# A change to a kernel

A Trainium2 kernel in raw Bass. Each change is traced through the code before it is run; then its result is given, and at the end why.

## The inputs

From the reference program:

~~~python
kernel_name = 'mk_adj_preln_d4_adj_r2_a3d23a'
~~~

The reference program's inputs, by name, type and shape:

~~~text
x: float32 [1354, 256]
adj: float32 [1354, 1354]
L0_gnn_W_sa: float32 [256, 256]
L0_gnn_a_sa: float32 [1, 512]
L0_gnn_W_gcnb: float32 [256, 256]
L0_gnn_b_gcnb: float32 [256]
L0_gnn_Wa: float32 [1, 512]
L0_gnn_ba: float32 [1]
L0_gnn_Wb: float32 [1, 512]
L0_gnn_bb: float32 [1]
L1_gnn_W: float32 [4, 64, 64]
L1_gnn_V: float32 [4, 2, 64, 1]
L1_gnn_enc_bn_gamma: float32 [256]
L1_gnn_enc_bn_beta: float32 [256]
L1_gnn_enc_mlp_W: float32 [256, 256]
L1_gnn_enc_mlp_b: float32 [256]
L1_gnn_enc_mlp_bn_gamma: float32 [256]
L1_gnn_enc_mlp_bn_beta: float32 [256]
L1_gnn_dec_mlp_W: float32 [256, 256]
L1_gnn_dec_mlp_b: float32 [256]
L1_gnn_dec_mlp_bn_gamma: float32 [256]
L1_gnn_dec_mlp_bn_beta: float32 [256]
L2_gnn_W: float32 [256, 256]
L2_gnn_b: float32 [256]
L3_gnn_weight: float32 [256, 256]
L3_gnn_bias: float32 [256]
~~~

## The kernel

This version passes the check below. Parts that the changes do not touch are left out, as marked.

~~~python
from contextlib import ExitStack
import concourse.bass as bass
from concourse import mybir
F32 = mybir.dt.float32
F16 = mybir.dt.float16
ALU = mybir.AluOpType
ACT = mybir.ActivationFunctionType
AX_X = mybir.AxisListType.X
ds = bass.ds
P = 128
LN_EPS = 1e-5
BN_EPS = 1e-6
L0_EPS = 1e-5
ADJ_EPS = 1e-8
NORM_EPS = 1e-8
def gnn_stack(nc, x_in, adj_t, weights, blocks, cols, rows, out):
    N = out.shape[0]
    D = out.shape[1]
    T = -(-N // P)
    NP = T * P
    W = adj_t.shape[1]
    NC = 3
    C = W // NC
    LAST = N - (T - 1) * P
    F = D // P
    H = 4
    DH = D // H
    RING = 4
    assert F == 2 and C * NC == W and C <= 512 and W >= N
    (W_SA, W_SA_T, MLP_E, MLP_D, W_L2, W_L3) = range(6)
    (W_BD, W_BD_T) = range(2)
    (E_G, E_B, EM_B, EM_G, EM_BB, DM_B, DM_G, DM_BB) = range(8)
    R_GCNB, R_L2B, R_L3B, R_BA = 0, D, 2 * D, 3 * D
    NR = 3 * D + 2
    with ExitStack() as ctx:
        def sb(name, width, dt=F32):
            return ctx.enter_context(nc.sbuf_tensor("sb_" + name, [P, width], dt))
        def sem(name):
            return ctx.enter_context(nc.semaphore(name))
# ... lines 40 to 58 left out
        DG = D + 2
# ... lines 60 to 90 left out
        ps = ctx.enter_context(nc.psum_tensor("ps", [P, 8, 512], F32))
# ... lines 92 to 97 left out
        TR = -(-T // 2)
        NCONST = 11
        spill = nc.dram_tensor("spill", [2 * T * P, W], F32, kind="Internal").ap()
        def fm(a, width=NP):
            return a[:, :].rearrange("p (f n) -> p f n", f=F)
        def chunks(a, f=0, width=NP):
            return a[:, f * width:f * width + W].rearrange("p (c n) -> p c n", c=NC)
# ... lines 105 to 129 left out
        tile_arg, tile_tanh, tile_exp, tile_masked, tile_used, tile_summed = (
            sem("tile_arg"), sem("tile_tanh"), sem("tile_exp"), sem("tile_masked"), sem("tile_used"), sem("tile_summed"))
# ... lines 132 to 148 left out
        X_CUTS = (0, 4, 8, T)
        CD = 4
# ... lines 151 to 153 left out
        HALVES = ((0, CD), (CD, T))
# ... lines 155 to 159 left out
        num_copied, elu_relu, elu_exp, aff_act, aff_dve, ncol_ready = (
            sem("num_copied"), sem("elu_relu"), sem("elu_exp"), sem("aff_act"), sem("aff_dve"), sem("ncol_ready"))
        MISC = ([("frow", hd, c) for hd in range(H) for c in range(NC)]
                + [(k, pr, c) for pr in range(2) for k, n in (("sums", 2), ("spread", NC)) for c in range(n)])
        ER = -(-T // 4)
        SR = DH + 1
        ST = 512 // SR
        N0, NE, ND, N3 = T, H * T, 2 * T, T
        B0, BE, BD, B3 = 0, N0, N0 + NE, N0 + NE + ND
        def node_block(a, f, q):
            return a[:, :].rearrange("p (t d) -> p t d", d=D)[:, 4 * q:min(4 * q + 4, T), f * P:(f + 1) * P]
        def bank_block(bank, q):
            k = min(4, T - 4 * q)
            return ps[:, bank, 0:k * P].rearrange("p (t d) -> p t d", d=P)
        def by_node(dst, bank, k):
            for c0, c1_, nu in ((0, ER - 1, 4), (ER - 1, ER, T - 4 * (ER - 1))):
                yield (dst[:, 4 * c0:4 * (c1_ - 1) + nu].rearrange("p (c u) -> p c u", u=nu),
                       ps[:, bank, 0:4 * 96].rearrange("p (u c r) -> p c u r", u=4, c=3)[:, c0:c1_, 0:nu, k])
        block = ctx.enter_context(nc.Block())
        @block.sync
        def _(sp):
            for k in range(3):
                a, b = X_CUTS[k], X_CUTS[k + 1]
                sp.dma_start(x[:, a * D:b * D].rearrange("p (t d) -> p t d", d=D),
                             x_in[a * P:b * P, :].rearrange("(t p) d -> p t d", p=P)).then_inc(x_ld[k], 16)
            def load_w(dst, src, s):
                sp.dma_start(dst.rearrange("p (f n) -> p f n", f=F),
                             src.rearrange("(f p) n -> p f n", p=P)).then_inc(s, 16)
            load_w(a2, cols["a2"], w0_loaded)
            load_w(wt[:, W_SA_T * F * D:(W_SA_T + 1) * F * D], weights[W_SA_T], w0_loaded)
# ... lines 190 to 238 left out
        def _(pool):
            own = [0]
            def link(ins):
                own[0] += 1
                ins.then_inc(pool_own, 1)
                pool.wait_ge(pool_own, own[0])
            link(pool.memset(ident[:, :], 0.0))
            link(pool.memset(epsv[:, :], ADJ_EPS))
            pool.affine_select(out=ident[:, :], in_=ident[:, :], compare_op=ALU.not_equal, fill=1.0, base=0,
                               pattern=[[-1, P]], channel_multiplier=1).then_inc(consts, 1)
            pool.affine_select(out=epsv[:, T - 1:T], in_=epsv[:, T - 1:T], compare_op=ALU.is_ge, fill=0.0,
                               base=LAST - 1, pattern=[[0, 1]], channel_multiplier=-1).then_inc(consts, 1)
            pool.memset(ones[:, :], 1.0).then_inc(consts, 1)
            pool.memset(ones16[:, :], 1.0).then_inc(consts, 1)
# ... lines 253 to 259 left out
            def norm_power(layer):
                for k, (a, b) in enumerate(HALVES):
                    pool.wait_ge(lnvar, 2 * layer + k + 1)
                    link(pool.tensor_tensor(rstd[:, a:b], lnt[:, 4 * T + a:4 * T + b], mhalf[:, a:b], ALU.pow))
                    pool.tensor_tensor(nmr[:, a:b], lnt[:, 5 * T + a:5 * T + b], rstd[:, a:b], ALU.mult)\
                        .then_inc(lnpow, 1)
            def batch_power(k, blocks_=range(F)):
                for f in blocks_:
                    pool.wait_ge(bn_var, F * k + f + 1)
                    pool.tensor_tensor(bnv[:, f:f + 1], bnv[:, f:f + 1], mhalf[:, 0:1], ALU.pow).then_inc(bn_pow, 1)
            def node_values(j, base):
                pool.wait_ge(tile_used, base + j - 1)
                pool.tensor_copy(vs[:, ds((j % 2) * D, D)], h[:, ds(j * D, D)]).then_inc(vs_ready, 1)
            def sum_weights(j, base, before):
                pool.wait_ge(tile_masked, base + j + 1)
                pool.wait_ge(tile_summed, before + j)
                pool.tensor_tensor(s_acc[:, 0:W], s_acc[:, 0:W], ring[:, ds(((base + j) % RING) * W, W)],
                                   ALU.add).then_inc(tile_summed, 1)
            norm_power(0)
# ... lines 279 to 281 left out
            def sum_adjacency(j):
                pool.tensor_tensor(d_acc[:, 0:W], d_acc[:, 0:W], at[:, ds(j * W, W)],
                                   ALU.add).then_inc(tile_summed, 1)
                pool.wait_ge(tile_summed, j + 1)
# ... lines 286 to 308 left out
            def pair_values(pr, j):
                pool.tensor_copy(vs[:, ds(((pr * T + j) % 2) * P, P)],
                                 h[:, ds(j * D + pr * P, P)]).then_inc(vs_ready, 1)
# ... lines 312 to 337 left out
        def _(act):
            act.preload_act_table(ACT.Exp)
            act.wait_ge(consts, NCONST)
            def norm_apply(layer, halves=(0, 1), split=False):
                for k in halves:
                    a, b = HALVES[k]
                    act.wait_ge(lnpow, 2 * layer + k + 1)
                    for t in range(a, b):
                        act.activation(h[:, t * D:(t + 1) * D], x[:, t * D:(t + 1) * D], ACT.Relu,
                                       bias=nmr[:, t:t + 1], scale=rstd[:, t:t + 1]).then_inc(h_done, 1)
                    if split:
                        act.wait_ge(h_done, T * layer + b)
                        act.activation(h_hi[:, a * D:b * D], h[:, a * D:b * D], ACT.Copy).then_inc(h16_hi, 1)
            def copy_aggregate(done, count, dst):
                act.wait_ge(done, count)
                act.activation(chunks(dst), ps[:, 0:NC, 0:C], ACT.Copy).then_inc(agg_copied, 1)
# ... lines 354 to 361 left out
            def score_exp(j):
                act.wait_ge(tile_arg, j + 1)
                act.wait_ge(r3_copied, 8)
                act.activation(ring[:, ds((j % RING) * W, W)], tt[:, ds((j % 2) * W, W)], ACT.Exp,
                               bias=srt[:, ds(j, 1)], scale=-1.0).then_inc(tile_exp, 1)
# ... lines 367 to 385 left out
            norm_apply(1)
            def tanh(base, m, head_of, node_of):
                act.activation(tt[:, ds((m % 3) * W, W)], frow[:, ds(head_of(m) * W, W)], ACT.Tanh,
                               bias=f2[:, ds(head_of(m) * T + node_of(m), 1)], scale=0.5).then_inc(tile_tanh, 1)
            def exp(base, m):
                act.wait_ge(tile_tanh, base - BE + m + 1)
                act.wait_ge(tile_used, base + m - RING + 1)
                act.wait_ge(ring_saved, BE + NE if base == BD else base + m - RING + 1)
                act.wait_ge(f2_copied, 2 * H)
                act.activation(ring[:, ds(((base + m) % RING) * W, W)], tt[:, ds((m % 3) * W, W)], ACT.Exp,
                               scale=0.5).then_inc(tile_exp, 1)
            def tiles(base, a, b, head_of, node_of):
                with act.Fori(a, b) as m:
                    act.wait_ge(tile_exp, base + m - 1)
                    if base == BE:
                        act.wait_ge(frow_ready, NC * ((m + 1) // T) + NC)
                    act.wait_ge(f2_copied, 2 * H)
                    tanh(base, m + 1, head_of, node_of)
                    exp(base, m)
            def batch_affine(k, dst, src):
                act.wait_ge(bn_cols, F * k + 1)
                act.activation(chunks(dst), src, ACT.Identity, bias=bnv[:, 2 * F:2 * F + 1],
                               scale=bnv[:, F:F + 1]).then_inc(aff_act, 1)
            def elu_exp_part(n, f, nbias, ready, count):
                e = frow[:, 2 * f * W:(2 * f + 1) * W]
                act.wait_ge(ready, count)
                act.activation(e.rearrange("p (c n) -> p c n", c=NC), ps[:, f * NC:(f + 1) * NC, 0:C], ACT.Relu,
                               bias=nbias, scale=-1.0).then_inc(elu_relu, 1)
                act.wait_ge(elu_relu, n + 1)
                act.activation(e, e, ACT.Exp, scale=-1.0).then_inc(elu_exp, 1)
# ... lines 416 to 436 left out
            SPLIT = T + 6
# ... lines 438 to 468 left out
        def _(dve):
            own = [0]
            def link(ins):
                own[0] += 1
                ins.then_inc(dve_own, 1)
                dve.wait_ge(dve_own, own[0])
            def note(ins):
                own[0] += 1
                ins.then_inc(dve_own, 1)
            def row_stats(t):
                dve.bn_stats(stats[:, ds(t * 6, 6)], x[:, ds(t * D, D)]).then_inc(stats_done, 1)
            def norm_half(layer, half):
                a, b = HALVES[half]
                dve.wait_ge(stats_done, T * layer + b)
                s = stats[:, :].rearrange("p (t k) -> p k t", k=6)[:, :, a:b]
                total, diff, m2, d2, var, nmean = (lnt[:, k * T + a:k * T + b] for k in range(6))
                note(dve.tensor_tensor(total, s[:, 1], s[:, 4], ALU.add))
                note(dve.tensor_tensor(diff, s[:, 1], s[:, 4], ALU.subtract))
                link(dve.tensor_tensor(m2, s[:, 2], s[:, 5], ALU.add))
                note(dve.tensor_tensor(d2, diff, diff, ALU.mult))
                note(dve.tensor_scalar(nmean, total, -0.5, None, ALU.mult))
                link(dve.tensor_scalar(m2, m2, 1.0 / D, LN_EPS, ALU.mult, ALU.add))
                dve.scalar_tensor_tensor(var, d2, 0.25, m2, ALU.mult, ALU.add).then_inc(lnvar, 1)
            def round_stats(layer, r):
                for t in range(2 * r, min(2 * r + 2, T)):
                    row_stats(t)
                    for half, (a, b) in enumerate(HALVES):
                        if t == b - 1:
                            norm_half(layer, half)
            def copy_transposes(batch, dst):
                for r in range(TR):
                    dve.wait_ge(tr_done, batch * TR + r + 1)
                    k = min(2, T - 2 * r) * P
                    dve.tensor_copy(fm(dst)[:, :, 2 * r * P:2 * r * P + k],
                                    ps[:, 6 + r % 2, 0:F * 2 * P].rearrange("p (f n) -> p f n", f=F)[:, :, 0:k])\
                       .then_inc(tr_copied, 1)
            def copy_aggregate(done, count, dst):
                dve.wait_ge(done, count)
                dve.tensor_copy(chunks(dst, 1), ps[:, NC:2 * NC, 0:C]).then_inc(agg_copied, 1)
            def copy_rows(n, bank):
                dve.wait_ge(rows_mm, n)
                for a, b, w in ((0, 32 * (ER - 1), 512), (32 * (ER - 1), 96, NP - 512 * (ER - 1))):
                    dve.tensor_copy(row_buf[a:b, 0:w], ps[a:b, bank, 0:w]).then_inc(rows_copied, 1)
            def on_diagonal(values, done):
                for j in range(T):
                    d = at[:, j * W + j * P:j * W + min((j + 1) * P, W)]
                    dve.scalar_tensor_tensor(d, ident[:, 0:d.shape[1]], values[:, j:j + 1], d, ALU.mult,
                                             ALU.add).then_inc(done, 1)
# ... lines 517 to 522 left out
            def cast(j):
                dve.wait_ge(adj_ld[j], 16)
                dve.tensor_copy(at[:, j * W:(j + 1) * W], landing[j]).then_inc(cast_dve, 1)
            def low_parts(layer):
                for k, (a, b) in enumerate(HALVES):
                    dve.wait_ge(h16_hi, 2 * layer + k + 1)
                    dve.tensor_tensor(h_lo[:, a * D:b * D], h[:, a * D:b * D], h_hi[:, a * D:b * D],
                                      ALU.subtract).then_inc(h16_done, 1)
# ... lines 531 to 560 left out
            def score_arg(j):
                dve.scalar_tensor_tensor(tt[:, ds((j % 2) * W, W)], frow[:, 0:W], sr99[:, ds(j, 1)],
                                         frow[:, W:2 * W], ALU.add, ALU.max).then_inc(tile_arg, 1)
            def mask(n, j):
                dve.wait_ge(tile_exp, n + 1)
                w = ring[:, ds((n % RING) * W, W)]
                dve.tensor_tensor(w, w, at[:, ds(j * W, W)], ALU.mult).then_inc(tile_masked, 1)
# ... lines 568 to 594 left out
            def l0_mix(r):
                dve.wait_ge(np_mm, r + 1)
                for u in range(min(2, T - 2 * r)):
                    t = 2 * r + u
                    dve.scalar_tensor_tensor(e_pair[r % 2][:, u * D:(u + 1) * D], ps[:, r % 4, u * D:(u + 1) * D],
                                             ca[:, t:t + 1], xb[:, t * D:(t + 1) * D], ALU.mult, ALU.add)\
                       .then_inc(np_mixed, 1)
            def degrees():
                link(dve.tensor_scalar(dmax, ps[:, 7, 384:384 + T], 1.0, None, ALU.max))
                link(dve.reciprocal(dinv, dmax))
                note(dve.tensor_scalar(deg1, dmax, 1.0, None, ALU.add))
                link(dve.tensor_scalar(ndeg1, dmax, -1.0, -1.0, ALU.mult, ALU.add))
                dve.sem_inc(dinv_ready, 1)
# ... lines 608 to 639 left out
            def misc(*name):
                u = MISC.index(name)
                dve.wait_ge(misc_mm, u + 1)
                return 6 + u % 2
            def copy_frow(hd):
                for c in range(NC):
                    b = misc("frow", hd, c)
                    a = hd * W + c * C
                    dve.tensor_copy(frow[:, a:a + C], ps[:, b, 0:C]).then_inc(frow_ready, 1)
                    dve.wait_ge(frow_ready, NC * hd + c + 1)
                    dve.sem_inc(misc_read, 1)
# ... lines 651 to 656 left out
            def masks(first, j0, j1):
                with dve.Fori(j0, j1) as j:
                    mask(first + j, j)
            def copy_head(hd):
                b, pr = hd % 2, hd // 2
                mine, other = b * DH, (1 - b) * DH
                banks = ps[:, b * NC:(b + 1) * NC, 0:C]
                dve.wait_ge(tile_used, BE + (hd + 1) * T)
                dve.tensor_scalar(chunks(rinv, pr)[mine:mine + DH], banks[other:other + DH], 0.25, None,
                                  ALU.max).then_inc(head_copied, 1)
                if hd < H - 1:
                    dve.tensor_copy(chunks(ga, pr)[mine:mine + DH], banks[mine:mine + DH]).then_inc(head_copied, 1)
            def invert(pr):
                for k in range(2):
                    b = misc("sums", pr, k)
                    n = min(ST, T - k * ST)
                    link(dve.reciprocal(rcol[:, 2 * k * ST:2 * (k * ST + n)].rearrange("p (t s) -> p t s", s=2),
                                        ps[:, b, 0:n * SR].rearrange("p (t r) -> p t r", r=SR)[:, :, 0:SR:DH]))
                    dve.sem_inc(misc_read, 1)
                dve.tensor_copy(rbc.rearrange("p (k d) -> p k d", d=DH),
                                rcol[:, :].unsqueeze(2).to_broadcast([P, 2 * T, DH])).then_inc(rbc_ready, 1)
            def normalise(pr, chunks_=range(NC)):
                for c in chunks_:
                    b = misc("spread", pr, c)
                    w = min(4 * P, W - c * 4 * P)
                    a = pr * NP + c * 4 * P
                    note(dve.tensor_copy(rinv[:, a:a + w], ps[:, b, 0:w]))
                    dve.tensor_tensor(ga[:, a:a + w], ga[:, a:a + w], ps[:, b, 0:w], ALU.mult)\
                       .then_inc(norm_ready, 1)
                    dve.wait_ge(norm_ready, NC * pr + c + 1)
                    dve.sem_inc(misc_read, 1)
            for hd in range(H):
# ... lines 689 to 694 left out
                if hd == 2:
                    masks(first, 3, T - 1)
                    invert(0)
                    masks(first, T - 1, T)
                elif hd == 3:
                    masks(first, 3, 6)
                    normalise(0, range(2))
                    masks(first, 6, T - 1)
                    normalise(0, range(2, NC))
                    masks(first, T - 1, T)
                else:
                    masks(first, 3, T)
            def batch_stats(k, f, src, gamma, beta):
                for c in range(NC):
                    last = dve.bn_stats(bnst[:, (f * NC + c) * 6:(f * NC + c + 1) * 6], src(c, min(C, N - c * C)))
                    (link if c == NC - 1 else note)(last)
                link(dve.bn_aggr(bnag[:, f * 2:(f + 1) * 2], bnst[:, f * NC * 6:(f + 1) * NC * 6]))
                mean, var = bnag[:, 2 * f:2 * f + 1], bnag[:, 2 * f + 1:2 * f + 2]
                rs_, a, b = (bnv[:, i * F + f:i * F + f + 1] for i in range(3))
                dve.tensor_scalar(rs_, var, BN_EPS, None, ALU.add).then_inc(bn_var, 1)
                dve.wait_ge(bn_pow, F * k + f + 1)
                link(dve.tensor_tensor(a, rs_, col(gamma, f), ALU.mult))
                link(dve.tensor_tensor(b, mean, a, ALU.mult))
                dve.tensor_tensor(b, col(beta, f), b, ALU.subtract).then_inc(bn_cols, 1)
            def batch_affine(k, dst, src):
                dve.wait_ge(bn_cols, F * k + 2)
                dve.tensor_scalar(chunks(dst, 1), src, bnv[:, F + 1:F + 2], bnv[:, 2 * F + 1:2 * F + 2],
                                  ALU.mult, ALU.add).then_inc(aff_dve, 1)
            def elu(n, f, which, residual, dst, done):
                e = frow[:, 2 * f * W:(2 * f + 1) * W].rearrange("p (c n) -> p c n", c=NC)
                v = ps[:, f * NC:(f + 1) * NC, 0:C]
                dve.wait_ge(elu_exp, n + 1)
                if residual is None:
                    dve.scalar_tensor_tensor(chunks(dst, f), e, -1.0, v, ALU.add, ALU.max).then_inc(done, 1)
                    return
                link(dve.scalar_tensor_tensor(chunks(dst, f), e, ncol[:, (2 * which + 1) * F + f:(2 * which + 1) * F + f + 1],
                                              v, ALU.add, ALU.max))
                dve.scalar_tensor_tensor(dst[:, f * NP:f * NP + W], dst[:, f * NP:f * NP + W],
                                         col((EM_B, DM_B)[which], f), residual[:, f * NP:f * NP + W],
                                         ALU.add, ALU.add).then_inc(done, 1)
            def col(i, f):
                return colv[:, f * 8 + i:f * 8 + i + 1]
            def in_ga(f):
                return lambda c, n: ga[:, f * NP + c * C:f * NP + c * C + n]
            def projected_stats(f):
                dve.wait_ge(proj_mm, f + 1)
                batch_stats(0, f, lambda c, n: ps[:, f * NC + c, 0:n], E_G, E_B)
            projected_stats(0)
            copy_head(H - 1)
            invert(1)
            dve.wait_ge(num_copied, 1)
            normalise(1)
            projected_stats(1)
            batch_affine(0, gb, ps[:, NC:2 * NC, 0:C])
            masks(BD, 0, 3)
            dve.wait_ge(aff_dve, 1)
            dve.wait_ge(aff_act, 1)
            for f in range(F):
                elu(f, f, 0, gb, ga, mlp_sum)
                dve.wait_ge(mlp_sum, f + 1)
                batch_stats(1, f, in_ga(f), EM_G, EM_BB)
            batch_affine(1, ht, chunks(ga, 1))
            def average(q):
                dve.wait_ge(tile_used, BD + T * (q + 1))
                dve.tensor_tensor(chunks(ga, q), ps[:, q * NC:(q + 1) * NC, 0:C], chunks(rinv, q),
                                  ALU.mult).then_inc(norm_dec, 1)
            masks(BD, 3, T)
            for q in range(ER):
                dve.wait_ge(emb_mm, ER + q + 1)
                dve.tensor_copy(node_block(h, 1, q), bank_block(6 + (ER + q) % 2, q)).then_inc(emb_dve, 1)
            masks(BD + T, 0, 3)
            average(0)
            masks(BD + T, 3, 7)
            elu(F, 0, 0, None, gb, dec_ready)
            masks(BD + T, 7, T)
            dve.wait_ge(tile_masked, BD + ND)
            on_diagonal(deg1, diag_added)
            average(1)
            elu(F + 1, 1, 0, None, gb, dec_ready)
            dve.wait_ge(dec_ready, F)
            for f in range(F):
                elu(2 * F + f, f, 1, gb, ga, mlp_sum)
                dve.wait_ge(mlp_sum, F + f + 1)
                batch_stats(2, f, in_ga(f), DM_G, DM_BB)
            batch_affine(2, ht, chunks(ga, 1))
            for r in range(TR):
                dve.wait_ge(tr_done, 2 * TR + r + 1)
                a, b = 2 * r * D, min(2 * r + 2, T) * D
                dve.tensor_tensor(x[:, a:b], x[:, a:b], ps[:, 6 + r % 2, 0:b - a], ALU.add).then_inc(tr_copied, 1)
                if r:
                    dve.wait_ge(tr_copied, 2 * TR + r)
                    round_stats(2, r - 1)
            dve.wait_ge(tr_copied, 3 * TR)
            round_stats(2, TR - 1)
            low_parts(1)
            copy_aggregate(agg_done, 2, ga)
            def l2_scale(r):
                dve.wait_ge(np_mm, TR + r + 1)
                for u in range(min(2, T - 2 * r)):
                    dve.scalar_tensor_tensor(e_pair[r % 2][:, u * D:(u + 1) * D], ps[:, r % 4, u * D:(u + 1) * D],
                                             dinv[:, 2 * r + u:2 * r + u + 1], rowv[:, R_L2B:R_L2B + D], ALU.mult,
                                             ALU.add).then_inc(np_mixed, 1)
            l2_scale(0)
            for r in range(TR):
                if r:
                    dve.wait_ge(np_done, TR + r)
                if r + 1 < TR:
                    l2_scale(r + 1)
                if r:
                    round_stats(3, r - 1)
                a, k = 2 * r * D, min(2, T - 2 * r) * D
                dve.wait_ge(np_mixed, T + min(2 * r + 2, T))
                dve.scalar_tensor_tensor(x[:, a:a + k], e_pair[r % 2][:, 0:k], 0.0, x[:, a:a + k], ALU.max,
                                         ALU.add).then_inc(np_done, 1)
            dve.wait_ge(np_done, 2 * TR)
            round_stats(3, TR - 1)
            copy_transposes(3, ht)
            def square_norms(a, b):
                for t in range(a, b):
                    dve.wait_ge(hn_copied, t + 1)
                    note(dve.scalar_tensor_tensor(gb[:, t * D:(t + 1) * D], h[:, t * D:(t + 1) * D], 1.0,
                                                  h[:, t * D:(t + 1) * D], ALU.mult, ALU.mult,
                                                  accum_out=n2[:, t:t + 1]))
            def norm_floor(half):
                a, b = HALVES[half]
                dve.wait_ge(dve_own, own[0])
                dve.tensor_scalar(n2[:, a:b], n2[:, a:b], NORM_EPS * NORM_EPS, None, ALU.max).then_inc(nrm_done, 1)
            def unit_rows(half):
                dve.wait_ge(nrm_pow, half + 1)
                for t in range(*HALVES[half]):
                    dve.tensor_scalar(ga[:, t * D:(t + 1) * D], h[:, t * D:(t + 1) * D], nsum[:, t:t + 1], None,
                                      ALU.mult).then_inc(hn_done, 1)
            square_norms(*HALVES[0])
            norm_floor(0)
            square_norms(HALVES[1][0], HALVES[1][0] + 3)
            unit_rows(0)
            square_norms(HALVES[1][0] + 3, T)
            norm_floor(1)
            for r in range(TR):
                if r == 2:
                    unit_rows(1)
                dve.wait_ge(hi_done, r + 1)
                k = min(2, T - 2 * r)
                hi = fm(h_hi)[:, :, 2 * r * P:(2 * r + k) * P]
                dve.tensor_tensor(fm(h_lo)[:, :, 2 * r * P:(2 * r + k) * P],
                                  ps[:, 6 + r % 2, 0:F * 2 * P].rearrange("p (f n) -> p f n", f=F)[:, :, 0:k * P],
                                  hi, ALU.subtract).then_inc(tr_copied, 1)
            dve.wait_ge(agg_done, 2)
            dve.wait_ge(diag_added, T)
            on_diagonal(ndeg1, diag_removed)
            dve.wait_ge(diag_removed, T)
            with dve.Fori(0, T) as j:
                dve.wait_ge(sim_exp, NC * j + NC)
                w = ring[:, ds(((B3 + j) % RING) * W, W)]
                dve.scalar_tensor_tensor(w, at[:, ds(j * W, W)], epsv[:, ds(j, 1)], w, ALU.add, ALU.mult)\
                   .then_inc(tile_masked, 1)
            dve.tensor_tensor(x[:, :].rearrange("p (t d) -> p t d", d=D), x[:, :].rearrange("p (t d) -> p t d", d=D),
                              rowv[:, R_L3B:R_L3B + D].unsqueeze(1).to_broadcast([P, T, D]), ALU.add)\
               .then_inc(bias_done, 1)
            copy_rows(4, 6)
            dve.wait_ge(cols_mm, 4)
            for d, v in by_node(rs, 7, 0):
                link(dve.tensor_scalar(d, v, 1e-30, None, ALU.max))
            link(dve.reciprocal(rs, rs))
            copy_aggregate(tile_used, B3 + T, ga)
            dve.wait_ge(bias_done, 1)
            for t in range(T):
                dve.wait_ge(tr_done, 5 * TR + t // 2 + 1)
                a = (t % 2) * D
                last = dve.scalar_tensor_tensor(x[:, t * D:(t + 1) * D], ps[:, 6 + (t // 2) % 2, a:a + D],
                                                rs[:, t:t + 1], x[:, t * D:(t + 1) * D], ALU.mult, ALU.add)
                last.then_inc(np_done, 1)
        @block.tensor
        def _(pe):
            pe.wait_ge(consts, NCONST)
            def weight(i, f):
                return wt[:, (i * F + f) * D:(i * F + f + 1) * D]
            def to_feature_major(batch, src, ready, base, every=1):
                for r in range(TR):
                    pe.wait_ge(ready, base + min(2 * r + 2, T))
                    if r >= 2:
                        pe.wait_ge(tr_copied, batch * TR + r - 1)
                    for f in range(F):
                        for u in range(min(2, T - 2 * r)):
                            a = (2 * r + u) * D + f * P
                            last = pe.transpose(ps[:, 6 + r % 2, f * 2 * P + u * P:f * 2 * P + (u + 1) * P],
                                                src[:, a:a + P], ident[:, :])
                    last.then_inc(tr_done, 1)
            def to_node_major(batch, src):
                for r in range(TR):
                    if r >= 2:
                        if batch == 5:
                            pe.wait_ge(np_done, 2 * TR + 2 * (r - 1))
                        else:
                            pe.wait_ge(tr_copied, batch * TR + r - 1)
                    for u in range(min(2, T - 2 * r)):
                        for f in range(F):
                            a = f * NP + (2 * r + u) * P
                            last = pe.transpose(ps[:, 6 + r % 2, u * D + f * P:u * D + (f + 1) * P],
                                                src[:, a:a + P], ident[:, :])
                    last.then_inc(tr_done, 1)
            def node_product(dst, src, t, rhs, n):
                for f in range(F):
                    last = pe.matmul(dst, src[:, f * NP + t * P:f * NP + (t + 1) * P], rhs(f)[:, 0:n],
                                     start=f == 0, stop=f == F - 1)
                return last
            def keep_clock(n, bank):
                with pe.Fori(0, n):
                    for _ in range(4):
                        pe.matmul(ps[:, bank, 384:512], ident[:, :], ident[:, :], start=True, stop=True)
            def node_rows(bank, src, values):
                for f, v in enumerate(values):
                    for c in range(ER):
                        w = min(512, NP - 512 * c)
                        last = pe.matmul(ps[32 * c:32 * c + 32, bank, 0:w], v,
                                         src[:, f * NP + 512 * c:f * NP + 512 * c + w], start=f == 0,
                                         stop=f == len(values) - 1)
                last.then_inc(rows_mm, 1)
            def node_columns(n, bank):
                pe.wait_ge(rows_copied, 2 * n)
                for u in range(4):
                    k = 32 * len(range(u, T, 4))
                    last = pe.transpose(ps[:, bank, u * 96:u * 96 + k], row_buf[0:k, u * P:(u + 1) * P],
                                        ident[0:k, 0:k])
                last.then_inc(cols_mm, 1)
            def aggregate(k):
                def tile(j, start, stop):
                    for f in range(F):
                        for part in (h_hi, h_lo):
                            for c in range(NC):
                                last = pe.matmul(ps[:, f * NC + c, 0:C], part[:, ds(j * D + f * P, P)],
                                                 at[:, ds(j * W + c * C, C)], start=start and part is h_hi,
                                                 stop=stop and part is h_lo)
                    return last
                pe.wait_ge(h16_done, k + 1)
                tile(0, True, False)
                with pe.Fori(1, CD) as j:
                    tile(j, False, False)
                pe.wait_ge(h16_done, k + 2)
                with pe.Fori(CD, T - 1) as j:
                    if k == 0:
                        pe.wait_ge(cast_act, j - CD + 1)
                        pe.wait_ge(cast_dve, CD)
                    tile(j, False, False)
                if k == 0:
                    pe.wait_ge(cast_act, T - CD)
                tile(T - 1, False, True).then_inc(agg_done, 1)
            def weighted(base, vbase):
                def tile(j, slot, start, stop):
                    pe.wait_ge(vs_ready, vbase + j + 1)
                    pe.wait_ge(tile_masked, base + j + 1)
                    for f in range(F):
                        for c in range(NC):
                            last = pe.matmul(ps[:, f * NC + c, 0:C], vs[:, slot * D + f * P:slot * D + (f + 1) * P],
                                             ring[:, ds(((base + j) % RING) * W + c * C, C)], start=start, stop=stop)
                    last.then_inc(tile_used, 1)
                return tile
            pe.wait_ge(w0_loaded, 16 * NW0)
            for d in range(F):
                for f in range(F):
                    last = pe.matmul(ps[:, 0, d * 2:d * 2 + 2], weight(W_SA_T, f)[:, d * P:(d + 1) * P],
                                     a2[:, f * 2:f * 2 + 2], start=f == 0, stop=f == F - 1)
            last.then_inc(c0_mm, 1)
            to_feature_major(0, h, h_done, 0)
            pe.wait_ge(c0_copied, 1)
            pe.wait_ge(tr_copied, TR)
            node_rows(7, ht, [r3[:, f * 32:(f + 1) * 32] for f in range(F)])
            pe.wait_ge(cb_ready, F)
            for c in range(NC):
                for f in range(F):
                    last = pe.matmul(ps[:, 2 + c, 0:C], cb[:, f * P:(f + 1) * P],
                                     ht[:, f * NP + c * C:f * NP + (c + 1) * C], start=f == 0, stop=f == F - 1)
            last.then_inc(srow_mm, 1)
            node_columns(1, 6)
            pe.wait_ge(cast_dve, CD)
            pe.wait_ge(srow_copied, 1)
            aggregate(0)
            pe.wait_ge(agg_copied, 2)
            pe.wait_ge(wl0_loaded, 16 * NWL0)
            pe.wait_ge(r3_copied, 8)
            for t in range(T):
                if t >= 2:
                    pe.wait_ge(xb_added, 2 * (t - 1))
                node_product(ps[:, 6 + t % 2, 0:DG], ga, t, lambda f: wg[:, f * DG:(f + 1) * DG], DG)\
                    .then_inc(xb_mm, 1)
            tile = weighted(B0, 0)
            tile(0, 0, True, False)
            with pe.Fori(1, T - 2, 2) as j:
                tile(j, 1, False, False)
                tile(j + 1, 0, False, False)
            tile(T - 2, 1, False, False)
            pe.wait_ge(tile_summed, 2 * T)
            pe.wait_ge(xb_added, 2 * T)
            node_rows(6, s_acc, [ones[:, 0:32]])
            for t in range(T):
                pe.matmul(ps[:, 7, 384 + t:385 + t], d_acc[:, t * P:(t + 1) * P], ones16[:, 0:1], start=True, stop=True)
            tile(T - 1, 0, False, True)
            node_columns(2, 7)
            def node_products(src, i, read_before):
                for r in range(TR):
                    if r >= 4:
                        pe.wait_ge(np_mixed, read_before + 2 * (r - 3))
                    for u in range(min(2, T - 2 * r)):
                        last = node_product(ps[:, r % 4, u * D:(u + 1) * D], src, 2 * r + u, lambda f: weight(i, f), D)
                    last.then_inc(np_mm, 1)
            pe.wait_ge(agg_copied, 4)
            node_products(gb, W_SA, 0)
            pe.wait_ge(w_loaded, 16 * NWR)
            pe.wait_ge(np_mixed, T)
            for pr in range(F):
                last = pe.matmul(ps[:, 0, pr * 8:pr * 8 + 8], wbd[:, (W_BD_T * F + pr) * P:(W_BD_T * F + pr + 1) * P],
                                 vb[:, pr * 8:(pr + 1) * 8], start=True, stop=True)
            last.then_inc(c1_mm, 1)
            pe.wait_ge(dinv_ready, 1)
            to_feature_major(1, h, h_done, T)
            pe.wait_ge(cb_ready, F + H)
            pe.wait_ge(tr_copied, 2 * TR)
            def misc(*name):
                u = MISC.index(name)
                if u >= 2:
                    pe.wait_ge(misc_read, u - 1)
                return 6 + u % 2
            def make_frow(hd):
                pr = hd // 2
                for c in range(NC):
                    b = misc("frow", hd, c)
                    pe.matmul(ps[:, b, 0:C], cb[:, hd * P:(hd + 1) * P],
                              ht[:, pr * NP + c * C:pr * NP + (c + 1) * C], start=True, stop=True)\
                      .then_inc(misc_mm, 1)
            node_rows(1, ht, [c1[:, f * 32:(f + 1) * 32] for f in range(F)])
            make_frow(0)
            node_columns(3, 2)
            def gather_sums(pr):
                pe.wait_ge(head_copied, 4 * pr + 4 if pr == 0 else 2 * H - 1)
                for k in range(2):
                    b = misc("sums", pr, k)
                    for t in range(k * ST, min((k + 1) * ST, T)):
                        last = pe.transpose(ps[:, b, (t - k * ST) * SR:(t - k * ST + 1) * SR],
                                            rinv[0:SR, pr * NP + t * P:pr * NP + (t + 1) * P], ident[0:SR, 0:SR])
                    last.then_inc(misc_mm, 1)
            def spread_inverse(pr, chunks_=range(NC)):
                pe.wait_ge(rbc_ready, pr + 1)
                for c in chunks_:
                    b = misc("spread", pr, c)
                    for t in range(4 * c, min(4 * c + 4, T)):
                        last = pe.transpose(ps[:, b, (t - 4 * c) * P:(t - 4 * c + 1) * P],
                                            rbc[:, t * P:(t + 1) * P], ident[:, :])
                    last.then_inc(misc_mm, 1)
            def project(which, pr):
                for c in range(NC):
                    last = pe.matmul(ps[:, pr * NC + c, 0:C], wbd[:, (which * F + pr) * P:(which * F + pr + 1) * P],
                                     ga[:, pr * NP + c * C:pr * NP + (c + 1) * C], start=True, stop=True)
                last.then_inc(proj_mm, 1)
            pe.wait_ge(f2_copied, 2 * H)
            for hd in range(H):
                b = hd % 2
                if hd >= 2:
                    pe.wait_ge(head_copied, 2 * (hd - 1))
                def enc_tile(j, par, start, stop):
                    n = hd * T + j
                    pe.wait_ge(vs_ready, T + n + 1)
                    pe.wait_ge(tile_masked, BE + n + 1)
                    for c in range(NC):
                        last = pe.matmul(ps[:, b * NC + c, 0:C], vs[:, (b * 2 + par) * P:(b * 2 + par + 1) * P],
                                         ring[:, ds(((BE + n) % RING) * W + c * C, C)], start=start, stop=stop)
                    return last.then_inc(tile_used, 1)
                s = (hd * T) % 2
                enc_tile(0, s, True, False)
                if hd < H - 1:
                    make_frow(hd + 1)
                if hd == 3:
                    spread_inverse(0, range(2))
                with pe.Fori(1, 5, 2) as j:
                    enc_tile(j, 1 - s, False, False)
                    enc_tile(j + 1, s, False, False)
                if hd == 2:
                    gather_sums(0)
                if hd == 3:
                    spread_inverse(0, range(2, NC))
                with pe.Fori(5, T - 2, 2) as j:
                    enc_tile(j, 1 - s, False, False)
                    enc_tile(j + 1, s, False, False)
                if hd == H - 1:
                    pe.wait_ge(norm_ready, NC)
                    pe.wait_ge(head_copied, 2 * (H - 1))
                    project(W_BD, 0)
                enc_tile(T - 2, 1 - s, False, False)
                enc_tile(T - 1, s, False, True)
            def mlp_part(i, fi, fo):
                for c in range(NC):
                    last = pe.matmul(ps[:, fo * NC + c, 0:C], weight(i, fi)[:, fo * P:(fo + 1) * P],
                                     gb[:, fi * NP + c * C:fi * NP + (c + 1) * C], start=fi == 0, stop=fi == F - 1)
                return last
            gather_sums(1)
            spread_inverse(1)
            pe.wait_ge(norm_ready, 2 * NC)
            project(W_BD, 1)
            pe.wait_ge(aff_act, 1)
            mlp_part(MLP_E, 0, 0)
            pe.wait_ge(misc_read, len(MISC))
            keep_clock(2, 7)
            pe.wait_ge(aff_dve, 1)
            mlp_part(MLP_E, 1, 0).then_inc(mlp_mm, 1)
            mlp_part(MLP_E, 0, 1)
            mlp_part(MLP_E, 1, 1).then_inc(mlp_mm, 1)
            def embedding_to_node_major(f):
                for q in range(ER):
                    n = f * ER + q
                    if n >= 2:
                        pe.wait_ge(emb_act, min(n - 1, ER))
                        if n > ER + 1:
                            pe.wait_ge(emb_dve, n - 1 - ER)
                    for t in range(4 * q, min(4 * q + 4, T)):
                        last = pe.transpose(ps[:, 6 + n % 2, (t - 4 * q) * P:(t - 4 * q + 1) * P],
                                            ht[:, f * NP + t * P:f * NP + (t + 1) * P], ident[:, :])
                    last.then_inc(emb_mm, 1)
            keep_clock(5, 7)
            pe.wait_ge(aff_act, 2)
            embedding_to_node_major(0)
            for pr in range(2):
                def dec_tile(j, u, start, stop):
                    n, s = pr * T + j, pr * T + u
                    pe.wait_ge(vs_ready, T + NE + n + 1)
                    pe.wait_ge(loaded[s % 2], 16 * (n // 2 + 1))
                    pe.wait_ge(tile_masked, BD + n + 1)
                    for b, tile_ in ((0, back[:, s % RING * W:(s % RING + 1) * W]),
                                     (1, ring[:, (BD + s) % RING * W:((BD + s) % RING + 1) * W])):
                        for c in range(NC):
                            last = pe.matmul(ps[b * DH:(b + 1) * DH, pr * NC + c, 0:C],
                                             vs[:, s % 2 * P + b * DH:s % 2 * P + (b + 1) * DH],
                                             tile_[:, c * C:(c + 1) * C], start=start, stop=stop)
                    last.then_inc(tile_used, 1)
                dec_tile(0, 0, True, False)
                if pr == 1:
                    pe.wait_ge(norm_dec, 1)
                    project(W_BD_T, 0)
                with pe.Fori(1, 9, RING) as j:
                    for u in range(RING):
                        dec_tile(j + u, 1 + u, False, False)
                if pr == 0:
                    pe.wait_ge(aff_dve, 2)
                    embedding_to_node_major(1)
                else:
                    pe.wait_ge(dec_ready, 1)
                    mlp_part(MLP_D, 0, 0)
                dec_tile(9, 9, False, False)
                dec_tile(10, 10, False, True)
            pe.wait_ge(norm_dec, 2)
            project(W_BD_T, 1)
            pe.wait_ge(emb_dve, ER)
            keep_clock(3, 7)
            pe.wait_ge(dec_ready, F)
            mlp_part(MLP_D, 1, 0).then_inc(mlp_mm, 1)
            mlp_part(MLP_D, 0, 1)
            mlp_part(MLP_D, 1, 1).then_inc(mlp_mm, 1)
            keep_clock(12, 7)
            pe.wait_ge(aff_act, 3)
            pe.wait_ge(aff_dve, 3)
            to_node_major(2, ht)
            pe.wait_ge(tr_copied, 3 * TR)
            keep_clock(4, 7)
            pe.wait_ge(diag_added, T)
            aggregate(2)
            pe.wait_ge(agg_copied, 6)
            node_products(ga, W_L2, T)
            keep_clock(4, 7)
            to_feature_major(3, h, h_done, 3 * T)
            pe.wait_ge(tr_copied, 4 * TR)
            for t in range(T):
                if t >= 2:
                    pe.wait_ge(hn_copied, t - 1)
                node_product(ps[:, t % 2, 0:D], ht, t, lambda f: weight(W_L3, f), D).then_inc(hn_mm, 1)
            to_feature_major(4, ga, hn_done, 0)
            pe.wait_ge(tr_copied, 5 * TR)
            def similarity(j):
                for c in range(NC):
                    if c < 2:
                        pe.wait_ge(sim_exp, NC * j + c - 1)
                    else:
                        pe.wait_ge(sim_exp, NC * j + 1)
                    pairs = [(a, b, f) for a, b in ((h_hi, h_hi), (h_hi, h_lo), (h_lo, h_hi)) for f in range(F)]
                    for k, (a, b, f) in enumerate(pairs):
                        if k == 0:
                            pe.wait_ge(tr_copied, 5 * TR)
                        last = pe.matmul(psf[:, ds((6 + (j + c) % 2) * 512, C)], a[:, ds(f * NP + j * P, P)],
                                         b[:, f * NP + c * C:f * NP + (c + 1) * C], start=k == 0,
                                         stop=k == len(pairs) - 1)
                    last.then_inc(sim_mm, 1)
            def similarity_first():
                for c in range(NC):
                    if c == 2:
                        pe.wait_ge(sim_exp, 1)
                    pairs = [(a, b, f) for a, b in ((h_hi, h_hi), (h_hi, h_lo), (h_lo, h_hi)) for f in range(F)]
                    for k, (a, b, f) in enumerate(pairs):
                        last = pe.matmul(ps[:, 6 + c % 2, 0:C], a[:, f * NP:f * NP + P],
                                         b[:, f * NP + c * C:f * NP + (c + 1) * C], start=k == 0,
                                         stop=k == len(pairs) - 1)
                    last.then_inc(sim_mm, 1)
            tile = weighted(B3, T + NE + ND)
            similarity_first()
            similarity(1)
            tile(0, 0, True, False)
            with pe.Fori(1, T - 2, 2) as j:
                similarity(j + 1)
                tile(j, 1, False, False)
                similarity(j + 2)
                tile(j + 1, 0, False, False)
            similarity(T - 1)
            tile(T - 2, 1, False, False)
            pe.wait_ge(tile_summed, 3 * T + 1)
            node_rows(6, s_acc, [ones[:, 0:32]])
            tile(T - 1, 0, False, True)
            node_columns(4, 7)
            pe.wait_ge(agg_copied, 8)
            to_node_major(5, ga)
def kernel(**inputs):
    import numpy as np
    import concourse.bacc as bacc
    from concourse.bass_utils import run_bass_kernel_spmd
    a = {k: np.ascontiguousarray(v) for k, v in inputs.items()}
    n, d = a["x"].shape
    tiles = -(-n // P)
    width = -(-n // 3) * 3
    heads, dh = a["L1_gnn_W"].shape[:2]
    def zeros(*shape):
        return np.zeros(shape, np.float32)
    x = zeros(tiles * P, d)
    x[:n] = a["x"]
    adj_t = zeros(tiles * P, width)
    adj_t[:n, :n] = a["adj"].T
    bd, bdt, vb = zeros(d, P), zeros(d, P), zeros(d, 2 * heads)
    for i in range(heads):
        rows_, c = slice(i * dh, (i + 1) * dh), (i % 2) * dh
        bd[rows_, c:c + dh] = a["L1_gnn_W"][i]
        bdt[rows_, c:c + dh] = a["L1_gnn_W"][i].T
        vb[rows_, 2 * i] = a["L1_gnn_V"][i, 0, :, 0]
        vb[rows_, 2 * i + 1] = a["L1_gnn_V"][i, 1, :, 0]
    mats = [a["L0_gnn_W_sa"], a["L0_gnn_W_sa"].T, a["L1_gnn_enc_mlp_W"].T,
            a["L1_gnn_dec_mlp_W"].T, a["L2_gnn_W"], a["L3_gnn_weight"]]
    wa, wb, asa = a["L0_gnn_Wa"][0], a["L0_gnn_Wb"][0], a["L0_gnn_a_sa"][0]
    names = ["enc_bn_gamma", "enc_bn_beta", "enc_mlp_b", "enc_mlp_bn_gamma", "enc_mlp_bn_beta",
             "dec_mlp_b", "dec_mlp_bn_gamma", "dec_mlp_bn_beta"]
    arrays = {
        "in_x": x, "in_adj_t": adj_t, "in_mats": np.ascontiguousarray(np.stack(mats)),
        "in_blocks": np.ascontiguousarray(np.stack([bd, bdt])),
        "in_a2": np.ascontiguousarray(np.stack([asa[:d], asa[d:]], 1)),
        "in_wg": np.concatenate([a["L0_gnn_W_gcnb"], np.stack([wa[:d], wb[:d]], 1)], 1),
        "in_wr": np.ascontiguousarray(np.stack([wa[d:], wb[d:]], 1)),
        "in_vb": vb,
        "in_colv": np.ascontiguousarray(np.stack([a["L1_gnn_" + k] for k in names], 1)),
        "in_rows": np.concatenate([a["L0_gnn_b_gcnb"], a["L2_gnn_b"], a["L3_gnn_bias"], a["L0_gnn_ba"],
                                   a["L0_gnn_bb"]])[None],
    }
    nc = bacc.Bacc("TRN2", target_bir_lowering=False, num_devices=1)
    ap = {k: nc.dram_tensor(k, v.shape, mybir.dt.from_np(v.dtype), kind="ExternalInput").ap()
          for k, v in arrays.items()}
    out = nc.dram_tensor("out_0", (n, d), F32, kind="ExternalOutput").ap()
    gnn_stack(nc, ap["in_x"], ap["in_adj_t"], ap["in_mats"], ap["in_blocks"],
              {k: ap["in_" + k] for k in ("a2", "wg", "wr", "vb", "colv")}, ap["in_rows"], out)
    return run_bass_kernel_spmd(nc, [arrays], core_ids=[0]).results[0]["out_0"]
~~~

## The check

Each version is built for the chip and then run in the instruction-level simulator with its race detector on. The run must end, and the outputs must be finite and agree with the reference within bounds. A version can fail by a data race, a semaphore race, a deadlock, NaN or inf, wrong values, a read of memory that it has not written, or a refusal by the build. The simulator fills memory that was never written with NaN and refuses most reads of bytes that still belong to an earlier tile.

## Change 1, to the kernel above

~~~diff
--- before.py
+++ after.py
@@ -869,8 +869,10 @@
             pe.wait_ge(consts, NCONST)
             def weight(i, f):
                 return wt[:, (i * F + f) * D:(i * F + f + 1) * D]
-            def to_feature_major(batch, src, ready, base, every=1):
+            def to_feature_major(batch, src, ready, base):
                 for r in range(TR):
+                    if batch and r:
+                        keep_clock(1, 5)
                     pe.wait_ge(ready, base + min(2 * r + 2, T))
                     if r >= 2:
                         pe.wait_ge(tr_copied, batch * TR + r - 1)
@@ -900,7 +902,7 @@
                 return last
             def keep_clock(n, bank):
                 with pe.Fori(0, n):
-                    for _ in range(4):
+                    for _ in range(2):
                         pe.matmul(ps[:, bank, 384:512], ident[:, :], ident[:, :], start=True, stop=True)
             def node_rows(bank, src, values):
                 for f, v in enumerate(values):
@@ -999,6 +1001,7 @@
                     last.then_inc(np_mm, 1)
             pe.wait_ge(agg_copied, 4)
             node_products(gb, W_SA, 0)
+            keep_clock(8, 5)
             pe.wait_ge(w_loaded, 16 * NWR)
             pe.wait_ge(np_mixed, T)
             for pr in range(F):
@@ -1085,14 +1088,16 @@
                     last = pe.matmul(ps[:, fo * NC + c, 0:C], weight(i, fi)[:, fo * P:(fo + 1) * P],
                                      gb[:, fi * NP + c * C:fi * NP + (c + 1) * C], start=fi == 0, stop=fi == F - 1)
                 return last
+            keep_clock(3, 7)
             gather_sums(1)
+            keep_clock(2, 5)
             spread_inverse(1)
             pe.wait_ge(norm_ready, 2 * NC)
             project(W_BD, 1)
             pe.wait_ge(aff_act, 1)
             mlp_part(MLP_E, 0, 0)
             pe.wait_ge(misc_read, len(MISC))
-            keep_clock(2, 7)
+            keep_clock(4, 7)
             pe.wait_ge(aff_dve, 1)
             mlp_part(MLP_E, 1, 0).then_inc(mlp_mm, 1)
             mlp_part(MLP_E, 0, 1)
@@ -1108,7 +1113,7 @@
                         last = pe.transpose(ps[:, 6 + n % 2, (t - 4 * q) * P:(t - 4 * q + 1) * P],
                                             ht[:, f * NP + t * P:f * NP + (t + 1) * P], ident[:, :])
                     last.then_inc(emb_mm, 1)
-            keep_clock(5, 7)
+            keep_clock(14, 7)
             pe.wait_ge(aff_act, 2)
             embedding_to_node_major(0)
             for pr in range(2):
@@ -1142,22 +1147,22 @@
             pe.wait_ge(norm_dec, 2)
             project(W_BD_T, 1)
             pe.wait_ge(emb_dve, ER)
-            keep_clock(3, 7)
+            keep_clock(6, 7)
             pe.wait_ge(dec_ready, F)
             mlp_part(MLP_D, 1, 0).then_inc(mlp_mm, 1)
             mlp_part(MLP_D, 0, 1)
             mlp_part(MLP_D, 1, 1).then_inc(mlp_mm, 1)
-            keep_clock(12, 7)
+            keep_clock(24, 7)
             pe.wait_ge(aff_act, 3)
             pe.wait_ge(aff_dve, 3)
             to_node_major(2, ht)
             pe.wait_ge(tr_copied, 3 * TR)
-            keep_clock(4, 7)
+            keep_clock(8, 7)
             pe.wait_ge(diag_added, T)
             aggregate(2)
             pe.wait_ge(agg_copied, 6)
             node_products(ga, W_L2, T)
-            keep_clock(4, 7)
+            keep_clock(10, 7)
             to_feature_major(3, h, h_done, 3 * T)
             pe.wait_ge(tr_copied, 4 * TR)
             for t in range(T):
~~~

### Trace

1. The hunks in order.
- `to_feature_major`: the unused `every` goes. For `batch and r`, `keep_clock(1, 5)` is added ahead of the waits, touching PSUM bank 5, columns 384:512. Batches 1, 3 and 4 are affected.
- `keep_clock`: the body is 2 matmuls instead of 4.
- After `node_products(gb, W_SA, 0)`: new `keep_clock(8, 5)`.
- Ahead of `gather_sums(1)`: new `keep_clock(3, 7)`. Between it and `spread_inverse(1)`: new `keep_clock(2, 5)`.
- Existing bank 7 calls: 2 to 4, 5 to 14, 3 to 6, 12 to 24, 4 to 8, 4 to 10 trips.
No semaphore or buffer is added.

2. Operands. Each call issues `pe.matmul(ps[:, bank, 384:512], ident[:, :], ident[:, :], start=True, stop=True)`: K=128, M=128, 128 fp32 columns, inside one 2 KiB bank. `ident` is ready after `pe.wait_ge(consts, NCONST)` at the top. `to_feature_major` names `keep_clock` before its definition, but its first call follows both definitions, and batch 0 skips the call anyway. Both new kinds of call sit in Python code, not inside another `Fori`. No caller passes `every`. This closes.

3. Sizes. `X_CUTS = (0, 4, 8, T)` and `dec_tile(10, 10, False, True)` as the last tile give T=11. Hence N is above 1280, W >= 1281 and C >= 427. Columns 384:512 therefore overlap live data in 0:C of any bank holding an aggregate. Each call also writes all four quadrants.

4. `keep_clock(8, 5)` after the L0 node products. Does anything still read bank 5? The weighted B0 tiles put f=1, c=2 in bank 5. The second copy of that aggregate is covered by `pe.wait_ge(agg_copied, 4)` just ahead of `node_products`, after 2 had been reached for the first aggregate. The node products use `r % 4`, banks 0 to 3, and the degrees at `ps[:, 7, 384:384 + T]` are in bank 7. Closed by that wait.

5. Batch 1, r=1..5 (TR=6): transposes alternate between banks 6 and 7, and the keep-clock goes to 5. The next use of bank 5 is head 1's encoder, whose first tile has `start=True`. Batch 3, r=1 to 5: the aggregate in banks 0 to 5 was copied under `agg_copied` 6, and `l2_scale` reads banks 0 to 3. Batch 4: the `hn_mm` products use banks 0 and 1; bank 5 is next opened by `tile(0, 0, True, False)`. All three close.

6. `keep_clock(3, 7)`. MISC numbers: frow 0..11, sums(0) 12 and 13, spread(0) 14, 15 and 16, sums(1) 17 and 18, spread(1) 19, 20 and 21. The last earlier use of bank 7 is u=15, spread(0,1), read by `normalise(0, range(2))` over 512 columns. Could that read still be running? At hd=3, before `project(W_BD, 0)`, PE executes `pe.wait_ge(norm_ready, NC)`. Value 3 needs the `tensor_tensor` of chunk 2, and DVE reaches chunk 2 only after `dve.wait_ge(norm_ready, NC * pr + c + 1)` for chunk 1. The earlier `rinv` copy from the same bank stands ahead of that product on DVE's strict FIFO. Bank 7 is free; u=17 writes it afterwards on the same engine. Closed by the `norm_ready` wait.

7. `keep_clock(2, 5)`. What is in bank 5 here? Head 3 has b=1, so `enc_tile` accumulates `ps[:, b * NC + c, 0:C]`, banks 3, 4 and 5, ending at `enc_tile(T - 1, s, False, True)`. Its results are denominators in rows other=0..63 and numerators in rows mine=64..127.

8. Who reads them? `copy_head(3)` waits `tile_used >= BE + 4T` and takes rows 0..63 into `rinv`, one `head_copied`. The numerator copy is skipped by `if hd < H - 1:`. DVE then runs `invert(1)`, then `dve.wait_ge(num_copied, 1)`, then `normalise(1)`, which multiplies `ga`. So another engine fetches head 3's numerators and raises `num_copied`. No printed DVE or PE line raises it, and GpSimd cannot read PSUM, so ScalarE is what remains; the increment itself is in left-out lines.

9. What has PE waited on before `keep_clock(2, 5)`? `gather_sums(1)` waits `head_copied >= 2 * H - 1` = 7: heads 0, 1 and 2 give 2 each, and head 3's denominator copy gives the seventh. Then `misc` waits `misc_read >= 16` for u=17 and `>= 17` for u=18. `misc_read` 17 comes from sums(1,0), where DVE does `link(dve.reciprocal(...))` then the increment. Hmm-free correction of order: u=18 waits `misc_read >= u - 1` = 17, which counts u=0..16 only, all from pair 0 or earlier. Either way the DVE events covered all stand before `dve.wait_ge(num_copied, 1)`. PE has no `num_copied` wait of its own.

10. Was bank 5 protected before the change? The next PE write to banks 3..5 was `project(W_BD, 1)`, after `pe.wait_ge(norm_ready, 2 * NC)`. Those increments come from `normalise(1)`, which is after DVE's `num_copied` wait. The chain numerator copy, `num_copied`, `normalise(1)`, `norm_ready` 6, PE held. `spread_inverse(1)` in between writes only banks 6 and 7. The new call lands ahead of that chain.

11. Consequence. The identity matmuls write bank 5, rows 0..127, columns 384:512, while ScalarE's read of rows 64..127, columns 0:C, has no ordering against them. Both are released by head 3's last tile, by separate routes. Columns 384..C-1 overlap, so a late read would also take identity values as numerators. The Trainium skill's PSUM page says TensorE writing and ScalarE reading one bank and quadrant at once is a collision, and that hardware does not arbitrate. DVE's denominator read in the same bank is covered by `head_copied` 7, so only the numerators are exposed.

12. The remaining calls. `keep_clock(4, 7)` follows `pe.wait_ge(misc_read, len(MISC))` = 22. `keep_clock(14, 7)` has the same bank 7 state, with no transposes yet started. `keep_clock(6, 7)` follows `emb_dve >= ER`. `keep_clock(24, 7)` follows only MLP matmuls in banks 0..5 after that. `keep_clock(8, 7)` follows `tr_copied >= 3 * TR`, and `keep_clock(10, 7)` comes before batch 3 touches bank 7. Only trip counts change; these close.

13. Weighing. The one fault is `keep_clock(2, 5)`: an unordered PE write against the head 3 numerator read in bank 5. The lack of order holds on every schedule, so a race detector should report it before any comparison of values; wrong values are a secondary possibility if the copy is late. The forecast is a data race in PSUM bank 5.

Verdict before the run: it fails with a data race (chance of passing: 5 in 100).

### Result

The version failed with a data race.

~~~text
PsumBankConflict: PSUM bank conflict (core 0): PE WRITE(ps) and the earlier Activation READ(ps) both use PSUM bank 5, partitions 64-95, and nothing orders them: the earlier instruction is Activation instruction #153 and engine PE is only synchronized with Activation instructions through #151.
Prior Instruction I-893 : ACT Activation wait:S[tile_used]>=55 out=[dt.float32@sb_ga_set+181632:[[2816, 64], [1, 1356]]] in=[dt.float32@ps_set+263680:[[4096, 64], [512, 3], [1, 452]], 0, 1, 0] func=ActivationFunctionType.Copy  update:S[num_copied]++1
Current Instruction I-3656 :  PE Matmult out=[dt.float32@ps_set+2944:[[4096, 128], [1, 128]]] in=[dt.float32@sb_ident_set:[[128, 128], [1, 128]], dt.float32@sb_ident_set:[[128, 128], [1, 128]]] start_tensor_calc=True stop_tensor_calc=True tile_size=(128, 128) tile_position=(0, 0) 
~~~

## Trying a fix

Steps 7 to 11 found this fault. Activation #153, I-893, reads banks 3 to 5 (`ps_set+263680`, three runs of 452) and raises `num_copied`; PE's I-3656 writes `ps_set+2944`, 5 * 512 + 384. PE knows Activation only through #151. `keep_clock(2, 5)` needs its own `num_copied` wait; no other bank is free there.

~~~diff
--- before.py
+++ after.py
@@ -1091,4 +1091,5 @@
             keep_clock(3, 7)
             gather_sums(1)
+            pe.wait_ge(num_copied, 1)
             keep_clock(2, 5)
             spread_inverse(1)
~~~

The wait puts the identity writes after I-893, and `head_copied` 7 already covers DVE's denominator read. The new risk is a deadlock: between the wait and `norm_ready` 6 PE raises only `misc_mm` 20 to 22, and the last needs `misc_read` 20, itself behind `num_copied`. An earlier ScalarE wait on those is unlikely, though left-out lines hide it. The later calls on banks 5 and 7 follow their readers' waits, so a hidden second fault is a small risk. Chance of passing: 92 in 100.

The patched version passed the check.

The run confirms that `pe.wait_ge(num_copied, 1)` orders the bank 5 write; the patched version was not run on a chip. It cures the fault and keeps every call, but PE's `spread_inverse(1)`, which writes only banks 6 and 7, now waits for the numerator copy too. "no other bank is free there" rests partly on a guess: ScalarE's read of banks 0 to 2 stands in left-out lines.

## Why change 1 failed

The deciding rule is in the message and in the Trainium skill's PSUM page: a TensorE write and a ScalarE read of one bank and quadrant need an order. Before the change, `pe.wait_ge(norm_ready, 2 * NC)` ahead of `project(W_BD, 1)` supplied it. That page says the hardware does not arbitrate, so a chip would be harmed whenever the two overlap; whether they would in time is not run.

The trace in hindsight. The cause was reached. Steps 10 and 11 decided it, on the waits that step 9 counts.

Step 9 has one false sentence, "`misc_read` 17 comes from sums(1,0)". The 17th increment belongs to u=16, spread(0,2), and sums(1,0), u=17, gives 18. The step itself then counts u=0..16 correctly, and the finding stands.

Step 8 inferred ScalarE as the reader by elimination, with the increment in left-out lines; the message confirms an Activation Copy that updates `num_copied`. The patched version settles, for the checker, that the other bank 5 and bank 7 calls are ordered.

To carry over. When a matmul is placed in a PSUM bank, follow every access by another engine to that bank, in the quadrants the matmul writes, to a wait that PE has already passed, directly or through a chain of waits on other engines; a wait on one engine's copy of half the partitions does not by itself cover another engine's copy of the rest.
